# A change to a kernel

A Trainium2 kernel in raw Bass for eight cores. Each change is traced through the code before it is run; then its result is given, and at the end why.

## The inputs

From the reference program:

~~~python
kernel_name = 'mk_decoder_postln_d2_seqx_r8_7922b2'
~~~

The reference program's inputs, by name, type and shape, before any split over the cores:

~~~text
x: float32 [4, 256, 256]
itok_BxS_13_99985: int32 [4, 256]
ctx_2048: float32 [4, 256, 256]
pos_BxS2: int32 [4, 256]
itok_BxS_4096_4607: int32 [4, 256]
L0_attn_W_in: float32 [256, 1024]
L0_attn_conv_w: float32 [512, 1, 3]
L0_attn_conv_b: float32 [512]
L0_attn_W_x: float32 [512, 160]
L0_attn_W_dt: float32 [128, 512]
L0_attn_b_dt: float32 [512]
L0_attn_A_log: float32 [512, 16]
L0_attn_D: float32 [512]
L0_attn_W_out: float32 [512, 256]
L0_ffn_in_gamma: float32 [256]
L0_ffn_in_beta: float32 [256]
L0_ffn_agg_w: float32 [256, 256]
L0_ffn_agg_b: float32 [256]
L0_ffn_pn_gamma: float32 [256]
L0_ffn_pn_beta: float32 [256]
L0_ffn_d1_w: float32 [256, 1024]
L0_ffn_d1_b: float32 [1024]
L0_ffn_d2_w: float32 [1024, 256]
L0_ffn_d2_b: float32 [256]
L0_ffn_bc_w: float32 [256, 256]
L0_ffn_bc_b: float32 [256]
L0_ffn_gate_w: float32 [256, 256]
L0_ffn_gate_b: float32 [256]
L0_ffn_out_gamma: float32 [256]
L0_ffn_out_beta: float32 [256]
L1_attn_in_proj_w: float32 [10304, 256]
L1_attn_conv_w: float32 [6144, 1, 4]
L1_attn_conv_b: float32 [6144]
L1_attn_dt_bias: float32 [64]
L1_attn_A_log: float32 [64]
L1_attn_D: float32 [64]
L1_attn_norm_w: float32 [4096]
L1_attn_out_proj_w: float32 [256, 4096]
L1_xattn_Wq: float32 [2048, 256]
L1_xattn_Wk: float32 [512, 256]
L1_xattn_Wv: float32 [512, 256]
L1_xattn_Wo: float32 [256, 2048]
L1_xattn_q_norm_w: float32 [128]
L1_xattn_k_norm_w: float32 [128]
L1_ffn_router_weight: float32 [8, 256]
L1_ffn_gate_up_proj: float32 [8, 352, 256]
L1_ffn_down_proj: float32 [8, 256, 176]
L1_ffn_sh_gate_w: float32 [704, 256]
L1_ffn_sh_up_w: float32 [704, 256]
L1_ffn_sh_down_w: float32 [256, 704]
L1_ffn_shared_gate_w: float32 [1, 256]
~~~

## The kernel

This version passes the check below. Parts that the changes do not touch are left out, as marked.

~~~python
from contextlib import ExitStack
import numpy as np
import concourse.bass as bass
from concourse import mybir
F32 = mybir.dt.float32
F32R = mybir.dt.float32r
BF16 = mybir.dt.bfloat16
I32 = mybir.dt.int32
U32 = mybir.dt.uint32
ALU = mybir.AluOpType
ACT = mybir.ActivationFunctionType
AX = mybir.AxisListType
P = 128
# ... lines 14 to 16 left out
TOK = SEQ
NT = TOK // P
# ... lines 19 to 21 left out
MC = MI // P
SH, SP, SG, SK, CS = 64, 64, 8, 4, 32
# ... lines 24 to 46 left out
class Link:
    def __init__(self, eng, sem):
        self.eng, self.sem, self.n = eng, sem, 0
# ... lines 50 to 52 left out
    def wait(self, but=0):
        self.eng.wait_ge(self.sem, self.n - but)
# ... lines 55 to 61 left out
def rsqrt_seed(v, link, out, half, sign=1):
# ... lines 63 to 66 left out
def rsqrt_on_vector(v, link, out, var, tmp, eps, scale=1.0):
# ... lines 68 to 73 left out
    rsqrt_seed(v, link, out, half, sign=-1)
# ... lines 75 to 87 left out
        link(v.scalar_tensor_tensor(out=part, in0=part, scalar=-1.0, in1=half, op0=ALU.mult, op1=ALU.mult))
        link(v.scalar_tensor_tensor(out=out, in0=part, scalar=1.5, in1=out, op0=ALU.add, op1=ALU.mult))
# ... lines 90 to 98 left out
        self.feat = sb(name + "_feat", [P, KC, n * P])
        if parts:
            self.hi, self.lo = sb(name + "_hi", [P, KC, n * P], F32R), sb(name + "_lo", [P, KC, n * P], F32R)
class Shared:
    def __init__(self, nc, ctx, out):
        sb = lambda name, shape, dt=F32: ctx.enter_context(nc.sbuf_tensor(name, shape, dt))
# ... lines 105 to 107 left out
        self.own = Tokens(sb, "own", 1, parts=False)
# ... lines 109 to 116 left out
        self.attention = ahead_attention_split(self, ctx)
        self.ident = sb("ident", [P, P])
        self.ones = sb("ones", [P, P])
        self.stats = sb("stats", [P, NT, 6])
# ... lines 121 to 132 stand in the diff
    def tmp(self, n, parts=P):
        return [self.rs_tmp[0:parts, k, 0:n] for k in range(2)]
class PostNorm:
    def __init__(self, sh, tag, x, banks, parts=False, order=(0, 1)):
        self.sh, self.x, self.banks, self.parts, self.order = sh, x, banks, parts, order[0:x.n]
        self.y_ready = sh.sem(f"{tag}_y_ready")
        self.link = sh.sem(f"{tag}_norm_link")
        self.normed = sh.sem(f"{tag}_normed")
        self.turned = sh.sem(f"{tag}_turned")
# ... lines 142 to 144 left out
        tok, sh = self.x.tok, self.sh
# ... lines 146 to 149 left out
    def normalise(self, v, t, rstd):
        tok = self.x.tok
        v.tensor_scalar(tok[:, t, :], tok[:, t, :], self.sh.mean_var[:, t, 0:1], rstd, ALU.subtract, ALU.mult).then_inc(self.normed, 1)
    def vector(self, v, add=None, one_by_one=False):
        sh, tok, n = self.sh, self.x.tok, self.x.n
        link = Link(v, self.link)
# ... lines 156 to 172 left out
        for t in range(n if self.parts else 0):
            part = (slice(None), slice(None), slice(t * P, (t + 1) * P))
            v.wait_ge(self.x_feat_ready, t + 1)
            v.tensor_copy(self.x.hi[part], self.x.feat[part]).then_inc(self.hi_ready, 1)
            v.wait_ge(self.hi_ready, t + 1)
            v.tensor_tensor(self.x.lo[part], self.x.feat[part], self.x.hi[part], ALU.subtract).then_inc(self.lo_ready, 1)
# ... lines 179 to 184 left out
    def turn(self, pe, t):
# ... lines 186 to 189 left out
        mm.then_inc(self.turned, 1)
    def wait_feat(self, eng):
        eng.wait_ge(self.x_feat_ready, self.x.n)
    def wait_parts(self, eng):
        eng.wait_ge(self.lo_ready, self.x.n)
# ... lines 195 to 197 left out
    def take(self, act, t):
        act.wait_ge(self.turned, self.order.index(t) + 1)
        act.activation(self.x.feat[:, :, t * P:(t + 1) * P],
                       self.sh.psum[:, self.banks[t], 0:DM].rearrange("p (c n) -> p c n", c=KC),
                       ACT.Copy).then_inc(self.x_feat_ready, 1)
def columns(table):
    at, out = 0, {}
# ... lines 205 to 213 left out
def stage_mamba(nc, sh, io):
    with ExitStack() as ctx:
        def sb(name, shape, dt=F32):
            return ctx.enter_context(nc.sbuf_tensor(name, shape, dt))
# ... lines 218 to 241 left out
        dt_mm, dt_positive, abs_made, log_done, dt_ready, dtu_ready = (s("m_" + n) for n in (
# ... lines 243 to 246 left out
        y_gated, v_link = s("m_y_gated"), s("m_v_link")
# ... lines 248 to 256 left out
        psum = sh.psum
# ... lines 258 to 266 left out
        DECAY, Y, BC, DT_IN, Z, C = 0, MC, MC, MC + 1, MC + 2, MC + 2
# ... lines 268 to 275 left out
        def _(sp):
# ... lines 277 to 279 left out
            sp.dma_start(sh.all.feat[:, :, :], io["x_feat"]).then_inc(x_loaded, 16)
# ... lines 281 to 303 left out
        def _(pool):
            pool.memset(sh.ones[:, :], 1.0).then_inc(const_made, 1)
# ... lines 306 to 309 left out
            def take_first(q):
# ... lines 311 to 314 left out
                pool.tensor_tensor(w.rest[:, piece], w.rest[:, piece], w.parts[0][:, piece], ALU.subtract).then_inc(rest_made, 1)
            def make_third(q):
# ... lines 317 to 319 left out
                pool.tensor_tensor(w.parts[2][:, piece], w.rest[:, piece], w.parts[1][:, piece], ALU.subtract).then_inc(third_made, 1)
# ... lines 321 to 332 left out
            hi, lo = sh.attention.ctx_parts
# ... lines 334 to 416 left out
        def _(act):
# ... lines 418 to 435 left out
            for h, part in enumerate(HALVES):
                for m in range(part.start, part.stop):
                    act.wait_ge(dt_mm, m + 1)
                    act.activation(soft[:, m, :], psum[:, m, 0:TOK], ACT.Abs,
                                   bias=small[:, col["b_dt"]][:, m:m + 1]).then_inc(abs_made, 1)
# ... lines 441 to 550 left out
        sh.came = norm
        return block
ROPE = HD // 2
KT = 2 * SEQ // P
NS = KT + REP
NTAB = KT + 1
# ... lines 557 to 562 left out
class Rope:
# ... lines 564 to 591 left out
        link(v.scalar_tensor_tensor(out=out[:, :, :], in0=self.cyc[:, :, :], scalar=-(PI_1, PI_2, PI_3)[part],
                                    in1=(out if part else self.arg)[:, :, :], op0=ALU.mult, op1=ALU.add))
# ... lines 594 to 602 left out
    def tables(self, pool):
        pool.wait_ge(self.minus_made, 1)
        for source, cosine in ((self.rem, False), (self.arg, True)):
            pool.wait_ge(self.looked_up, 1 + cosine)
            for which, (c_tab, s_tab) in enumerate((self.q, self.k)):
                w = self.rows[:, 1 + 2 * which:3 + 2 * which, :]
                for half in range(2):
                    row = w[:, half, :] if cosine else (w[:, 0, :] if half else self.minus[:, which, :])
                    tab = (c_tab if cosine else s_tab)[:, :, half, :]
                    src = source[:, 0:KT, :] if which else source[:, KT:NTAB, :]
# ... lines 613 to 615 left out
NB = 2 * SG
NF = SI // P
class Ahead:
    STAGES = ("ids_and_positions", "thought_up", "thought_down", "experts", "thought", "attention_split", "ssd_d", "ssd", "attention", "moe")
    def __init__(self, sh, stage, ctx, side=None):
# ... lines 621 to 628 left out
    def load(self, sp, io):
        for t, source, spread in self.loads:
            src = across(io[source]) if spread else io[source]
# ... lines 632 to 664 left out
    sh.ctx_feat, sh.ctx_own = w.tile("ctx_feat", [P, KC, BATCH, SEQ]), w.tile("ctx_own", [P, KC, SEQ])
# ... lines 666 to 678 left out
def ahead_ssd(sh, ctx):
    w, first = Ahead(sh, "ssd", ctx), Ahead(sh, "ssd_d", ctx)
    w.conv, w.norm_w = w.tile("s_conv", [P, NF + NB, SK + 1]), w.tile("s_norm_w", [P, NF])
    w.w_dt, w.head, w.d = w.tile("s_w_dt", [P, KC, SH]), w.tile("s_head", [SH, 2]), first.tile("s_d", [P, SH], True)
# ... lines 683 to 685 left out
    w.eye_c, w.never_c, w.same_chunk = w.plain("s_eye_c", [P, CS]), w.plain("s_never_c", [P, CS]), w.plain("s_same_chunk", [P, P])
# ... lines 687 to 724 left out
        mm = pe.matmul(out, ones[:, :], src[:, c:c + 1], start=c == 0, stop=c == n - 1)
# ... lines 726 to 730 left out
def stage_token_experts(nc, sh, io):
    FC = SEQ // P
    sh.attention_late = ahead_attention(sh, sh.ctx)
    sh.ssd_ctx = ExitStack()
    sh.ssd = ahead_ssd(sh, sh.ssd_ctx)
    with ExitStack() as ctx:
        def sb(name, shape, dt=F32):
            return ctx.enter_context(nc.sbuf_tensor(name, shape, dt))
# ... lines 739 to 743 left out
        own_ready, v_link = s("e_own_ready"), s("e_v_link")
# ... lines 745 to 749 left out
        psum, ctxw = sh.psum, sh.ctx_feat
# ... lines 751 to 783 left out
        def _(act):
            for j in range(len(steps)):
                act.wait_ge(pre_done, j + 1)
                act.activation(hid[:, j, :], psum[:, j % BANKS, 0:TOK], ACT.Silu).then_inc(silu_done, 1)
# ... lines 788 to 791 left out
        def _(v):
# ... lines 793 to 796 left out
            for e in range(NEX):
                v.tensor_tensor(x_own[:, e, :, :], sh.all.feat[:, :, :], wide(e), ALU.mult).then_inc(own_ready, 1)
# ... lines 799 to 824 left out
        sh.came = norm
        return block
def stage_thought(nc, sh, io):
    HC = FH // P
    with sh.thought_ctx as ctx:
        def sb(name, shape, dt=F32):
            return ctx.enter_context(nc.sbuf_tensor(name, shape, dt))
# ... lines 832 to 846 left out
        v_link = s("f_v_link")
# ... lines 848 to 853 left out
        psum = sh.psum
        last = x.feat[:, :, SEQ - 1]
        SUM, UP, DOWN, MEAN, GATE, BC = 0, 1, 2, 3, 4, 5
# ... lines 857 to 866 left out
        def _(pe):
            sums = lambda out, src: sum_over_partitions(pe, out, sh.ones, src)
            gate = lambda t: psum[:, GATE, t * DM:(t + 1) * DM]
            def beside(n):
# ... lines 871 to 875 left out
                else:
                    pe.matmul(gate(t), sh.ones[0:1, :], a.rows[:, 1, :], start=False, stop=True).then_inc(gate_mm, 1)
# ... lines 878 to 912 left out
        def _(act):
            sh.bring_in(act, ACT.Gelu)
            came.take(act, came.order[1])
            for i in range(K_STEPS):
                act.wait_ge(pre_ready, i + 1)
                act.activation(hid[:, :], pre[:, :], ACT.Gelu).then_inc(gelu_done, 1)
# ... lines 919 to 924 stand in the diff
            link = Link(v, v_link)
            vec = lambda name: small[:, col[name]]
            minus_mean = lambda out, src: v.scalar_tensor_tensor(out=out, in0=total.broadcast_to([P, KC]), scalar=-1.0 / DM,
                                                                 in1=src, op0=ALU.mult, op1=ALU.add)
# ... lines 929 to 999 left out
        sh.came = norm
# ... lines 1001 to 1009 left out
def read_kv(act, sh, bank, sq, first, g, val, done):
# ... lines 1011 to 1013 left out
    act.activation(val[:, g, :, :], kv_tiles(sh, bank)[:, :, HD:2 * HD], ACT.Copy).then_inc(done, 1)
# ... lines 1015 to 1017 left out
        self.sh, self.sq = sh, scratch.rearrange("p (g t n) -> p g t n", g=KVH, t=NT)
        self.mm, self.read = sh.sem("a_ctx_mm"), sh.sem("a_ctx_read")
# ... lines 1020 to 1027 left out
QUAD = P // CS
NEVER = -1e30
NPAIR = NF // 2
HEADS_FIRST = 1
PH = 2 * HPT
HR = SH // SG
NQ = SG
STEPS = HR // PH
BATCH_ROUNDS = 2
# ... lines 1037 to 1040 left out
RING_IN, RING_OUT = 2, 3
WHOLE_STEPS = 6
def ssd_constants(pool, k, tri, const):
    pool.memset(k.same_chunk[:, :], 1.0).then_inc(const, 1)
# ... lines 1045 to 1047 left out
    pool.memset(k.keep[:, 0:TOK:CS], 0.0).then_inc(const, 1)
    pool.affine_select(out=tri[:, :], in_=tri[:, :], compare_op=ALU.is_ge, fill=NEVER, base=0,
                       pattern=[[1, P]], channel_multiplier=-1).then_inc(const, 1)
    same = k.same_chunk[:, :].rearrange("p (c n) -> p c n", c=QUAD)
    pool.affine_select(out=same, in_=same, compare_op=ALU.is_ge, fill=0.0, base=0,
                       pattern=[[-CS, QUAD], [0, CS]], channel_multiplier=1).then_inc(const, 1)
    pool.wait_ge(const, 6)
    pool.affine_select(out=same, in_=same, compare_op=ALU.is_ge, fill=0.0, base=CS - 1,
                       pattern=[[CS, QUAD], [0, CS]], channel_multiplier=-1).then_inc(const, 1)
    for c in range(QUAD):
        own = slice(c * CS, (c + 1) * CS)
        pool.wait_ge(const, 7 + 2 * c)
        pool.tensor_copy(k.eye_c[own, :], k.ident[own, own]).then_inc(const, 1)
        pool.wait_ge(const, 8 + 2 * c)
        pool.tensor_copy(k.never_c[own, :], tri[own, own]).then_inc(const, 1)
    pool.wait_ge(const, 7 + 2 * QUAD)
def stage_ssd(nc, sh, io):
    with sh.ssd_ctx as ctx:
        def sb(name, shape, dt=F32):
            return ctx.enter_context(nc.sbuf_tensor(name, shape, dt))
# ... lines 1068 to 1071 left out
        acum, to_last, dt = (sb("s_" + n, [P, NT, SH]) for n in ("acum", "to_last", "dt"))
        neg_a = sb("s_neg_a", [SH, 1])
        dt_f, a_f, cum_f, last_f = (sb("s_" + n, [SH, TOK]) for n in ("dt_f", "a_f", "cum_f", "last_f"))
        cum_rows = sb("s_cum_rows", [P, 2, NT, CS, HB])
        bc, score = sb("s_bc", [P, 2, 2, TOK]), sb("s_score", [P, 2, NT, CS])
        acc, gate, yg, sq = (sb("s_" + n, [P, 2, 2, TOK]) for n in ("acc", "gate", "yg", "sq"))
        hid = sb("s_hid", [P, 2, NT, F2])
        sq_sum = sb("s_sq_sum", [P, 2, TOK])
        mat = sb("s_mat", [P, 2, NT * HR, P])
        CW = [P, NT, HR, CS]
        minus, score_dt, comp = (sb("s_" + n, CW[:1] + [2] + CW[1:]) for n in ("minus", "score_dt", "comp"))
        seg = sb("s_seg", [P, BATCH_ROUNDS, 2, NT, HR, CS])
        rs = sb("s_rs", [P, NT])
        cum_eye = sb("s_cum_eye", [P, BATCH_ROUNDS, NT, HR, CS])
        cum_dram = nc.dram_tensor("s_cum_dram", [NBATCH, NT, QUAD, CS * HB], F32, kind="Internal").ap()
        s = sh.sem
# ... lines 1088 to 1095 stand in the diff
        tap0, u_done, gate_done, hid_done, w_scaled, sq_done, exp_done, a_link = (s("s_" + n) for n in (
            "tap0", "u_done", "gate_done", "hid_done", "w_scaled", "sq_done", "exp_done", "a_link"))
        minus_done, score_dt_done, comp_done, sq_added, p_link = (s("s_" + n) for n in (
            "minus_done", "score_dt_done", "comp_done", "sq_added", "p_link"))
        x_hi_made, x_lo_made = s("s_x_hi_made"), s("s_x_lo_made")
# ... lines 1101 to 1107 stand in the diff
        X0, Z, HT, Y0, OUT, BC = 0, 2, 3, 4, 6, 7
        bank = lambda b: psum[:, b, :].rearrange("p (a n) -> p a n", a=2)
        flat = lambda ap: ap.rearrange("p a n -> p (a n)")
# ... lines 1111 to 1116 stand in the diff
        is_split = lambda i: WHOLE_STEPS <= i < NPAIR
        def make_w_lo(eng, i, which):
            parts = in_parts(i, which)
            eng.wait_ge(w_hi_made[which], i - WHOLE_STEPS + 1)
            eng.tensor_tensor(parts[:, 1], w_in[:, which, i % RING_IN], parts[:, 0], ALU.subtract).then_inc(w_lo_made[which], 1)
# ... lines 1122 to 1131 stand in the diff
        @block.sync
        def _(sp):
            def load_in(i, which):
                if i >= NPAIR:
                    return
                q, last = i % RING_IN, i - RING_IN
                if is_split(last):
# ... lines 1139 to 1146 left out
            def load_sums(b):
                if b >= 3:
                    sp.wait_ge(seg_done, BATCH_ROUNDS * (b - 1))
                for c in range(QUAD):
                    sp.dma_start(cum_rows[c * CS:(c + 1) * CS, b % 2, :, :, :].rearrange("p t n h -> p t (n h)"),
# ... lines 1152 to 1158 stand in the diff
                                 comp[own, r % 2].rearrange("p t h n -> p (t h) n")).then_inc(blocks_landed, 16)
            for i in range(RING_IN):
                for which in range(2):
                    load_in(i, which)
            for i in range(RING_OUT):
                load_out(i)
            load_in(RING_IN, 0)
            sp.wait_ge(copied, 1)
            for b in range(1, NBATCH):
                sp.dma_start(cum_dram[b].rearrange("t c (n h) -> (c n) t h", h=HB),
                             acum[:, :, b * HB:(b + 1) * HB]).then_inc(cum_stored, 16)
# ... lines 1170 to 1175 stand in the diff
                if i > RING_OUT:
# ... lines 1177 to 1182 stand in the diff
        def _(pe):
            def project(b, weights):
                for f in range(2):
                    for c in range(KC):
                        mm = pe.matmul(bank(b)[:, f, :], weights(f, c), x.feat[:, c, :], start=c == 0, stop=c == KC - 1)
                return mm
            def project_step(i, which, b):
                at_tile = lambda c, f: slice(c * F2 + f * P, c * F2 + (f + 1) * P)
                if not is_split(i):
                    pe.wait_ge(in_loaded[which][i % RING_IN], 16 * (i // RING_IN) + 16)
                    return project(b, lambda f, c: w_in[:, which, i % RING_IN, at_tile(c, f)])
                pe.wait_ge(x_lo_made, 1)
                pe.wait_ge(w_lo_made[which], i - WHOLE_STEPS + 1)
                for f in range(2):
                    for c in range(KC):
                        mm = split_products(pe, bank(b)[:, f, :], [in_parts(i, which)[:, part, at_tile(c, f)] for part in range(2)],
                                            (x.hi[:, c, :], x.lo[:, c, :]), c == 0, c == KC - 1)
# ... lines 1200 to 1206 stand in the diff
            def group_scores(r):
                pe.wait_ge(bc_done, r + 1)
                for t in range(NT):
                    tok = slice(t * P, (t + 1) * P)
                    mm = pe.matmul(psum[:, bc_bank(r), tok], bc[:, r % 2, 0, tok], bc[:, r % 2, 1, tok], start=True, stop=True)
                mm.then_inc(score_mm, 1)
            def turn_sums():
# ... lines 1214 to 1222 stand in the diff
                    pe.wait_ge(copied, 3)
                for t in range(NT):
                    mm = pe.matmul(bank(cum_bank(r))[:, t, :], k.same_chunk[:, :], cum_eye[:, r, t].rearrange("p h n -> p (h n)"),
                                   start=True, stop=True)
                mm.then_inc(spread_mm, 1)
            def turn_hidden(i):
# ... lines 1229 to 1231 left out
                else:
                    pe.wait_ge(seg_done, 1)
# ... lines 1234 to 1237 left out
            def chunk_products(i):
# ... lines 1239 to 1241 left out
                if i >= 2:
                    pe.wait_ge(yg_done, i - 1)
# ... lines 1244 to 1251 left out
                mm.then_inc(y_mm, 1)
            def output(i):
                if i == 0:
                    pe.wait_ge(seg_done, BATCH_ROUNDS)
                pe.wait_ge(w_scaled, 2 * i + 2)
                pe.wait_ge(yg_done, i + 1)
# ... lines 1258 to 1262 left out
            def sum_squares():
# ... lines 1264 to 1266 left out
                for t in range(NT):
                    for n, part in enumerate(parts):
                        mm = pe.matmul(psum[:, BC, t:t + 1], part[:, t * P:(t + 1) * P], sh.ones[:, 0:1], start=n == 0, stop=n == len(parts) - 1)
                mm.then_inc(sum_mm, 1)
            def project_x(i):
                if i < NPAIR:
                    if i >= 2:
# ... lines 1274 to 1302 stand in the diff
                    chunk_products(i - 1)
            k.wait(pe)
# ... lines 1305 to 1312 stand in the diff
        @block.scalar
        def _(act):
            link = Link(act, a_link)
            def last_tap(dst, b, rows, done):
                for f, row in enumerate(rows):
                    w = k.conv[:, row, :]
                    act.activation(dst[:, f, :], bank(b)[:, f, :], ACT.Identity, bias=w[:, SK:SK + 1],
                                   scale=w[:, SK - 1:SK]).then_inc(done, 1)
            def x_tap(i):
                act.wait_ge(x_mm, i + 1)
                if i >= 2:
                    act.wait_ge(ht_mm, i - 1)
                last_tap(acc[:, i % 2], X0 + i % 2, (2 * i, 2 * i + 1), tap0)
            def bc_tap(r):
                act.wait_ge(bc_mm, r + 1)
                if r >= 2:
                    act.wait_ge(score_mm, r - 1)
                last_tap(bc[:, r % 2], bc_bank(r), (NF + r, NF + SG + r), bc_tap0)
            def bc_silu(r):
                act.wait_ge(bc_conv, r + 1)
                act.activation(flat(bc[:, r % 2]), flat(bc[:, r % 2]), ACT.Silu).then_inc(bc_done, 1)
            def exponentials(first, count):
                act.wait_ge(seg_done, first + count)
                slots = seg[:, first % BATCH_ROUNDS:first % BATCH_ROUNDS + count].rearrange("p r a t h n -> p (r a t h n)")
                act.activation(slots, slots, ACT.Exp).then_inc(exp_done, count)
            def make_w_hi(i, which):
                q = i % RING_IN
                act.wait_ge(in_loaded[which][q], 16 * (i // RING_IN) + 16)
                done, slots = ((x_mm, 2), (z_mm, 1))[which]
                if is_split(i - slots):
# ... lines 1343 to 1352 stand in the diff
                        act.wait_ge(y_mm, i - 2)
# ... lines 1354 to 1359 stand in the diff
                        act.activation(w_out[:, q, f, :], w_out[:, q, f, :], ACT.Copy,
                                       scale=k.norm_w[:, 2 * (i - 1) + f:2 * (i - 1) + f + 1]).then_inc(w_scaled, 1)
                if exists(2):
                    act.wait_ge(yg_done, i - 1)
# ... lines 1364 to 1373 stand in the diff
                    if i >= 2:
                        act.wait_ge(yg_done, i - 1)
# ... lines 1376 to 1405 stand in the diff
        @block.gpsimd
        def _(pool):
            link = Link(pool, p_link)
            def spread_d(c):
                part = slice(c * SH // QUAD, (c + 1) * SH // QUAD)
                shape = [P, SH // QUAD, CS]
                pool.tensor_tensor(k.d_eye[:, part, :], k.d[:, part].unsqueeze(2).broadcast_to(shape),
                                   k.eye_c[:, :].unsqueeze(1).broadcast_to(shape), ALU.mult).then_inc(d_spread, 1)
            def take_off(r):
                if r >= 2:
                    pool.wait_ge(seg_done, r - 1)
                never = k.never_c[:, :].unsqueeze(1).unsqueeze(1).broadcast_to(CW)
                pool.tensor_tensor(minus[:, r % 2], never, heads(acum, r), ALU.subtract).then_inc(minus_done, 1)
            def scores_dt(r):
                pool.wait_ge(score_read, r + 1)
                if r >= 2:
                    pool.wait_ge(comp_done, r - 1)
                pool.tensor_tensor(score_dt[:, r % 2], score[:, r % 2].unsqueeze(2).broadcast_to(CW), heads(dt, r),
                                   ALU.mult).then_inc(score_dt_done, 1)
            def combine(r):
                c, e = comp[:, r % 2], seg[:, r % BATCH_ROUNDS]
                pool.wait_ge(exp_done, r + 1)
                pool.wait_ge(score_dt_done, r + 1)
                if r >= 2:
                    wait_blocks(pool, r - 2)
                link(pool.tensor_tensor(c, e[:, 0], e[:, 1], ALU.add))
                link(pool.tensor_tensor(c, c, score_dt[:, r % 2], ALU.mult))
                pool.wait_ge(d_spread, r * HR * QUAD // SH + 1)
                pool.tensor_tensor(c, c, k.d_eye[:, HR * r:HR * (r + 1), :].unsqueeze(1).broadcast_to(CW),
                                   ALU.add).then_inc(comp_done, 1)
            def add_squares(i):
                pool.wait_ge(sq_done, i + 1)
# ... lines 1438 to 1459 stand in the diff
            pool.wait_ge(copied, 1)
# ... lines 1461 to 1474 stand in the diff
            link = Link(v, v_link)
            def convolve(dst, b, rows, done):
                for back in range(1, SK):
                    for f, row in enumerate(rows):
# ... lines 1479 to 1487 left out
            def bc_convolve(r):
                v.wait_ge(bc_tap0, 2 * r + 2)
                convolve(bc[:, r % 2], bc_bank(r), (NF + r, NF + SG + r), bc_conv)
            def read_scores(r):
                v.wait_ge(score_mm, r + 1)
                if r >= 2:
                    v.wait_ge(score_dt_done, r - 1)
                for c in range(QUAD):
                    own = slice(c * CS, (c + 1) * CS)
                    ins = v.tensor_copy(score[own, r % 2, :, :],
                                        psum[own, bc_bank(r), 0:TOK].rearrange("p (t n) -> p t n", t=NT)[:, :, own])
                ins.then_inc(score_read, 1)
            def segments(r):
                b, n = divmod(r, BATCH_ROUNDS)
                if b == 0:
                    v.wait_ge(spread_mm, r + 1)
                    v.wait_ge(copied, 2)
                    cum = bank(cum_bank(r)).rearrange("p t (h n) -> p t h n", h=HR)
                else:
                    v.wait_ge(cum_loaded[b % 2], 16 * QUAD * ((b + 1) // 2))
                    cum = cum_rows[:, b % 2, :, :, n * HR:(n + 1) * HR].rearrange("p t n h -> p t h n")
                v.wait_ge(minus_done, r + 1)
                if r >= BATCH_ROUNDS:
# ... lines 1511 to 1523 stand in the diff
                    v.wait_ge(y_mm, i - 1)
                    v.wait_ge(gate_done, i - 1)
                    if i >= 4:
# ... lines 1527 to 1552 stand in the diff
            v.wait_ge(cum_ready, 1)
            chunks = lambda ap: ap.rearrange("p (c n) -> p c n", n=CS)
# ... lines 1555 to 1561 stand in the diff
            pipeline(NPAIR, step, 2)
            v.wait_ge(sum_mm, 1)
            rsqrt_on_vector(v, link, rs[:, :], psum[:, BC, 0:NT], sh.tmp(NT), 1e-6, scale=1.0 / SI)
            v.wait_ge(out_mm, NPAIR)
# ... lines 1566 to 1568 left out
        sh.came = norm
        return block
def stage_attention(nc, sh, io):
    sh.moe = ahead_moe(sh, sh.ctx)
    with ExitStack() as ctx:
        def sb(name, shape, dt=F32):
            return ctx.enter_context(nc.sbuf_tensor(name, shape, dt))
        (k_cos, k_sin), (q_cos, q_sin) = sh.rope.k, sh.rope.q
        x, own = sh.all, sh.own
# ... lines 1578 to 1587 left out
        neg_max, bias, total, inv = (sb("a_" + n, [P, 2]) for n in ("neg_max", "bias", "total", "inv"))
# ... lines 1589 to 1596 left out
        (ctx_parts_done, k_parts, q_parts, factors_done, k_split, q_split, bias_done, scaled, v_link) = (s("a_" + n) for n in (
            "ctx_parts_done", "k_parts", "q_parts", "factors_done", "k_split", "q_split", "bias_done", "scaled", "v_link"))
        k_sum, k_rot_done, q_rot_done = (s("a_" + n) for n in ("k_sum", "k_rot_done", "q_rot_done"))
        psum = sh.psum
        CTX, X, Q = ContextKV.BANK, 4, 6
        SCORE, K_TURN, Q_TURN, TURN, OUT, PV = 0, 2, 3, 4, 5, 6
# ... lines 1603 to 1615 left out
        def _(pool):
# ... lines 1617 to 1623 left out
            def norm_keys(g, b):
# ... lines 1625 to 1627 left out
                pool.tensor_tensor(flat, flat, rs[:, g, 0:KT].unsqueeze(2).broadcast_to([P, KT, HD]), ALU.mult).then_inc(k_rot_done, 1)
# ... lines 1629 to 1635 left out
        def _(pe):
            def project_x(g):
                if g >= 2:
                    pe.wait_ge(k_parts, g - 1)
                project_kv(pe, sh, X + g % 2, (x.hi, x.lo), g).then_inc(x_mm, 1)
# ... lines 1641 to 1719 left out
        def _(act):
# ... lines 1721 to 1733 left out
            def first_part_k(g):
                act.wait_ge(kt_mm, g + 1)
                act.activation(k_f[0][:, g, :], psum[:, K_TURN, :], ACT.Copy).then_inc(k_hi, 1)
            def first_part_q(g):
                act.wait_ge(qt_mm, g + 1)
                act.activation(q_f[0][:, g, :, :].rearrange("p h n -> p (h n)"), psum[:, Q_TURN, :], ACT.Copy).then_inc(q_hi, 1)
# ... lines 1740 to 1745 left out
            def probs_turned(n):
# ... lines 1747 to 1749 left out
                act.activation(prob_t[:, n % 2, :, :].rearrange("p c n -> p (c n)"), psum[:, TURN, :], ACT.Copy).then_inc(p_turned, 1)
            def attended(n):
# ... lines 1752 to 1754 left out
                act.activation(attn_f[:, n % 2, :], psum[:, PV, 0:P], ACT.Copy).then_inc(attn_read, 1)
# ... lines 1756 to 1774 left out
        def _(v):
# ... lines 1776 to 1787 left out
            def rotate(rot, t2, src, cos, sin, done):
                src = src.rearrange("p t (a n) -> p t a n", a=2)
# ... lines 1790 to 1858 left out
        sh.came = norm
# ... lines 1860 to 1864 left out
def stage_moe(nc, sh, io):
    with ExitStack() as ctx:
        def sb(name, shape, dt=F32):
            return ctx.enter_context(nc.sbuf_tensor(name, shape, dt))
# ... lines 1869 to 1879 left out
        const, r_mm, r_act, v_link = (s("x_" + n) for n in ("const", "r_mm", "r_act", "v_link"))
# ... lines 1881 to 1883 left out
        GU, TURN, OUT, ROUTE = 0, 2, 4, 5
        norm, came = PostNorm(sh, "x", x, banks=(OUT,)), sh.came
        psum = sh.psum
# ... lines 1887 to 1980 left out
    before = nc.snapshot_sems()
    sh.came = None
# ... lines 1983 to 2008 left out
        sh = Shared(nc, ctx, out)
# ... lines 2010 to 2013 left out
def lay_out(i):
# ... lines 2015 to 2038 left out
    conv = np.concatenate([sd("conv_w")[:, 0, :], sd("conv_b")[:, None]], axis=1)
# ... lines 2040 to 2058 left out
def lay_out_core(i, core):
    b, half = divmod(core, PAIR)
    own = slice(half * P, (half + 1) * P)
# ... lines 2062 to 2070 left out
def kernel(**inputs):
# ... lines 2072 to 2077 left out
    io = {n[3:]: nc.dram_tensor(n, a.shape, mybir.dt.from_np(a.dtype), kind="ExternalInput").ap() for n, a in in_maps[0].items()}
# ... lines 2079 to 2082 left out
~~~

## The check

Each version is built for the chip and then run in the instruction-level simulator with its race detector on. The run must end, and the outputs must be finite and agree with the reference within bounds. A version can fail by a data race, a semaphore race, a deadlock, NaN or inf, wrong values, a read of memory that it has not written, or a refusal by the build. The simulator fills memory that was never written with NaN and refuses most reads of bytes that still belong to an earlier tile.

## Change 1, to the kernel above

~~~diff
--- before.py
+++ after.py
@@ -121,12 +121,13 @@
         self.mean_var = sb("mean_var", [P, NT, 2])
         self.rstd = sb("rstd", [P, NT])
         self.rs_tmp = sb("rs_tmp", [P, 2, 16])
-        self.looked_at = sb("looked_at", [P, 1])
+        self.looked_at, self.looks = sb("looked_at", [P, 16]), 0
         self.psum = ctx.enter_context(nc.psum_tensor("psum", [P, 8, 512], F32))
     def sem(self, name):
         return self.nc.alloc_semaphore(name=name)
     def bring_in(self, act, function):
-        act.activation(self.looked_at[:, :], self.ones[:, 0:1], function)
+        act.activation(self.looked_at[:, self.looks:self.looks + 1], self.ones[:, 0:1], function)
+        self.looks = self.looks + 1
     def keep_clock(self, pe, bank, products):
         for _ in range(products):
             pe.matmul(self.psum[:, bank, 0:P], self.ones[:, :], self.ones[:, :], start=True, stop=True)
@@ -919,6 +920,7 @@
                 act.activation(hid_parts[:, :, 0], pre[:, :], ACT.Gelu).then_inc(gelu_done, 1)
             act.wait_ge(gate_mm, NT)
             act.activation(gate[:, :, :].rearrange("p t n -> p (t n)"), psum[:, GATE, :], ACT.Sigmoid).then_inc(gate_ready, 1)
+            sh.bring_in(act, ACT.Exp)
             norm.scalar(act)
         @block.vector
         def _(v):
@@ -1088,8 +1090,8 @@
         in_loaded = [[s(f"s_{n}_loaded{q}") for q in range(RING_IN)] for n in ("x", "z")]
         out_loaded = [s(f"s_out_loaded{q}") for q in range(RING_OUT)]
         cum_stored, cum_loaded = s("s_cum_stored"), [s(f"s_cum_loaded{q}") for q in range(2)]
-        dt_mm, dt_biased, log_done, last_ready, cum_ready, dt_ready, turned, copied = (s("s_" + n) for n in (
-            "dt_mm", "dt_biased", "log_done", "last_ready", "cum_ready", "dt_ready", "turned", "copied"))
+        dt_mm, abs_made, dt_positive, log_done, last_ready, cum_ready, dt_ready, turned, copied = (s("s_" + n) for n in (
+            "dt_mm", "abs_made", "dt_positive", "log_done", "last_ready", "cum_ready", "dt_ready", "turned", "copied"))
         bc_mm, bc_tap0, bc_conv, bc_done, score_mm, score_read = (s("s_" + n) for n in (
             "bc_mm", "bc_tap0", "bc_conv", "bc_done", "score_mm", "score_read"))
         x_mm, z_mm, ht_mm, y_mm, out_mm, sum_mm = (s("s_" + n) for n in ("x_mm", "z_mm", "ht_mm", "y_mm", "out_mm", "sum_mm"))
@@ -1101,7 +1103,7 @@
         w_hi_made, w_lo_made = ([s(f"s_w_{n}_{part}_made") for n in ("x", "z")] for part in ("hi", "lo"))
         eye_made, spread_mm = s("s_eye_made"), s("s_spread_mm")
         blocks_landed, d_spread = s("s_blocks_landed"), s("s_d_spread")
-        conv, yg_done, seg_done, mat_done, v_link = (s("s_" + n) for n in ("conv", "yg_done", "seg_done", "mat_done", "v_link"))
+        conv, yg_done, seg_done, mat_cleared, v_link = (s("s_" + n) for n in ("conv", "yg_done", "seg_done", "mat_cleared", "v_link"))
         norm = PostNorm(sh, "h", x, banks=(4, 5), parts=True)
         context = ContextKV(sh, cum_rows[:, 0].rearrange("p t n h -> p (t n h)"))
         psum = sh.psum
@@ -1111,6 +1113,7 @@
         heads = lambda tile, r: tile[:, :, HR * r:HR * (r + 1)].unsqueeze(3).broadcast_to(CW)
         bc_bank = lambda r: Y0 + r if r < BATCH_ROUNDS else BC
         cum_bank = lambda r: (HT, OUT)[r]
+        sums_bank = lambda n: OUT if n else BC
         block = Programs()
         whole = lambda tile: tile.rearrange("p c n -> p (c n)")
         in_parts = lambda i, which: w_z if which else w_x[:, i % 2]
@@ -1122,10 +1125,7 @@
         def is_early(i):
             return 1 <= i <= EARLY_STEPS
         def wait_blocks(eng, r):
-            if r < BATCH_ROUNDS:
-                eng.wait_ge(mat_done, r + 1)
-            else:
-                eng.wait_ge(blocks_landed, 16 * QUAD * (r - BATCH_ROUNDS + 1))
+            eng.wait_ge(blocks_landed, 16 * QUAD * (r + 1))
         def at(i, lead):
             r, rest = divmod(i + lead, STEPS)
             return [r] if rest == 0 and BATCH_ROUNDS <= r < NQ else []
@@ -1152,7 +1152,10 @@
                                  cum_dram[b, :, c, :].partition_broadcast(CS)).then_inc(cum_loaded[b % 2], 16)
             def place_blocks(r):
                 sp.wait_ge(comp_done, r + 1)
-                sp.wait_ge(y_mm, STEPS * (r - 1))
+                if r < BATCH_ROUNDS:
+                    sp.wait_ge(mat_cleared, BATCH_ROUNDS)
+                else:
+                    sp.wait_ge(y_mm, STEPS * (r - 1))
                 for c in range(QUAD):
                     own = slice(c * CS, (c + 1) * CS)
                     sp.dma_start(mat[own, r % 2, :, own],
@@ -1170,6 +1173,7 @@
             sp.wait_ge(cum_stored, 16 * (NBATCH - 1))
             load_sums(1)
             load_sums(2)
+            place_blocks(0)
             for i in range(RING_IN, NPAIR + 1):
                 load_in(i, 1)
                 load_in(i + 1, 0)
@@ -1177,6 +1181,8 @@
                     load_out(i - 1)
                 if (i - 1) % SB == RING_OUT and 3 <= (i - 1) // SB + 2 < NBATCH:
                     load_sums((i - 1) // SB + 2)
+                if i == RING_IN + 1:
+                    place_blocks(1)
                 if i % STEPS == 0 and BATCH_ROUNDS <= i // STEPS < NQ:
                     place_blocks(i // STEPS)
         @block.tensor
@@ -1200,7 +1206,7 @@
                 return mm
             def project_bc(r):
                 if r == BATCH_ROUNDS:
-                    pe.wait_ge(dt_biased, 1)
+                    pe.wait_ge(copied, 1)
                 elif r > BATCH_ROUNDS:
                     pe.wait_ge(score_read, r)
                 project(bc_bank(r), lambda f, c: k.w_bc[:, f * SG + r, c, :]).then_inc(bc_mm, 1)
@@ -1214,9 +1220,10 @@
                 for n, (src, ready) in enumerate(((cum_f, cum_ready), (last_f, last_ready), (dt_f, dt_ready))):
                     pe.wait_ge(ready, 1)
                     for t in range(NT):
-                        mm = pe.transpose(psum[:, OUT, (n * NT + t) * SH:(n * NT + t + 1) * SH], src[:, t * P:(t + 1) * P],
+                        mm = pe.transpose(psum[:, sums_bank(n), (n * NT + t) * SH:(n * NT + t + 1) * SH], src[:, t * P:(t + 1) * P],
                                           sh.ident[0:SH, 0:SH])
-                mm.then_inc(turned, 1)
+                    if n != 1:
+                        mm.then_inc(turned, 1)
             def spread_sums(r):
                 pe.wait_ge(eye_made, r + 1)
                 if r == 1:
@@ -1274,29 +1281,26 @@
                         pe.wait_ge(conv, i - 1)
                     project_step(i, 0, X0 + i % 2).then_inc(x_mm, 1)
             def step(i, exists):
-                if not is_early(i):
+                if i > 0 and not is_early(i):
                     project_x(i)
-                if i == 0:
-                    turn_sums()
-                for r in at(i, 2 * STEPS):
-                    project_bc(r)
                 if exists(1):
                     turn_hidden(i - 1)
                 if exists(0):
                     if i >= 1:
                         pe.wait_ge(gate_done, i)
                     project_step(i, 1, Z).then_inc(z_mm, 1)
-                if i == 0:
-                    for r in range(BATCH_ROUNDS):
-                        spread_sums(r)
-                        group_scores(r)
+                if i in (1, 2):
+                    group_scores(i)
                 if i == NPAIR + 1:
                     context.tensor(pe, range(HEADS_FIRST))
                     sum_squares()
                 if exists(2):
                     output(i - 2)
+                for r in at(i, 2 * STEPS):
+                    project_bc(r)
                 for r in at(i, 2 * STEPS - 1):
-                    group_scores(r)
+                    if r > BATCH_ROUNDS:
+                        group_scores(r)
                 if is_early(i + 1):
                     project_x(i + 1)
                 if exists(1):
@@ -1305,8 +1309,13 @@
             for c in range(KC):
                 mm = pe.matmul(psum[0:SH, BC, 0:TOK], k.w_dt[:, c, :], x.feat[:, c, :], start=c == 0, stop=c == KC - 1)
             mm.then_inc(dt_mm, 1)
-            for r in range(BATCH_ROUNDS):
-                project_bc(r)
+            project_bc(0)
+            project_x(0)
+            turn_sums()
+            spread_sums(0)
+            group_scores(0)
+            project_bc(1)
+            spread_sums(1)
             pipeline(NPAIR, step, 2)
             context.tensor(pe, range(HEADS_FIRST, KVH))
             norm.tensor(pe, busy=(6, 8), spare=BC)
@@ -1343,10 +1352,8 @@
                     act.wait_ge(done, i - slots + 1)
                 act.activation(in_parts(i, which)[:, 0], w_in[:, which, q], ACT.Copy).then_inc(w_hi_made[which], 1)
             def step(i, exists):
-                if exists(0) and not is_early(i):
+                if exists(0) and i > 0 and not is_early(i):
                     x_tap(i)
-                for r in at(i, 2 * STEPS):
-                    bc_tap(r)
                 if exists(1):
                     act.wait_ge(ht_mm, i)
                     if i >= 3:
@@ -1354,6 +1361,12 @@
                     act.activation(flat(hid[:, (i - 1) % 2]), psum[:, HT, :], ACT.Copy).then_inc(hid_done, 1)
                     if is_split(i + 1):
                         make_w_hi(i + 1, 0)
+                    if i == 1:
+                        bc_silu(1)
+                        bc_tap(BATCH_ROUNDS)
+                    for r in at(i, 2 * STEPS - 1):
+                        if r > BATCH_ROUNDS:
+                            bc_silu(r)
                     q = (i - 1) % RING_OUT
                     act.wait_ge(out_loaded[q], 16 * ((i - 1) // RING_OUT) + 16)
                     for f in range(2):
@@ -1364,10 +1377,9 @@
                     if i >= 4:
                         act.wait_ge(sq_added, i - 2)
                     act.activation(flat(sq[:, i % 2]), flat(yg[:, i % 2]), ACT.Square).then_inc(sq_done, 1)
+                if i == BATCH_ROUNDS:
+                    bc_silu(i)
                 if exists(0):
-                    if i == 0:
-                        for r in range(BATCH_ROUNDS):
-                            exponentials(r, 1)
                     act.wait_ge(conv, i + 1)
                     act.activation(flat(acc[:, i % 2]), flat(acc[:, i % 2]), ACT.Silu).then_inc(u_done, 1)
                     act.wait_ge(z_mm, i + 1)
@@ -1376,30 +1388,36 @@
                     act.activation(flat(gate[:, i % 2]), psum[:, Z, :], ACT.Silu).then_inc(gate_done, 1)
                 if is_split(i + 1):
                     make_w_hi(i + 1, 1)
-                if is_early(i + 1):
+                if i >= 1 and is_early(i + 1):
                     x_tap(i + 1)
+                if i == 1:
+                    act.activation(whole(x.hi), whole(x.feat), ACT.Copy).then_inc(x_hi_made, 1)
+                if i >= BATCH_ROUNDS:
+                    for r in at(i, 2 * STEPS):
+                        bc_tap(r)
                 if i % SB == (2 if i < SB else 1) and (i // SB + 1) * BATCH_ROUNDS < NQ:
                     exponentials((i // SB + 1) * BATCH_ROUNDS, BATCH_ROUNDS)
-                for r in at(i, 2 * STEPS):
-                    bc_silu(r)
             k.wait(act)
-            act.activation(whole(x.hi), whole(x.feat), ACT.Copy).then_inc(x_hi_made, 1)
             link(act.activation(neg_a[:, :], k.head[:, 1:2], ACT.Exp))
             act.wait_ge(dt_mm, 1)
-            act.activation(dt_f[:, :], psum[0:SH, BC, 0:TOK], ACT.Identity, bias=k.head[:, 0:1]).then_inc(dt_biased, 1)
-            act.wait_ge(dt_biased, 1)
-            link(act.activation(a_f[:, :], dt_f[:, :], ACT.Abs))
+            act.activation(a_f[:, :], psum[0:SH, BC, 0:TOK], ACT.Abs, bias=k.head[:, 0:1]).then_inc(abs_made, 1)
+            act.wait_ge(abs_made, 1)
             link(act.activation(a_f[:, :], a_f[:, :], ACT.Exp, scale=-1.0))
             act.activation(a_f[:, :], a_f[:, :], ACT.Ln, bias=1.0).then_inc(log_done, 1)
-            for r in range(BATCH_ROUNDS):
-                bc_tap(r)
+            bc_tap(0)
+            x_tap(0)
+            for n, dst in enumerate((acum, to_last, dt)):
+                act.wait_ge(turned, 1 if n == 0 else 2)
+                act.activation(dst[:, :, :].rearrange("p t h -> p (t h)"), psum[:, sums_bank(n), n * NT * SH:(n + 1) * NT * SH],
+                               ACT.Copy).then_inc(copied, 1)
             sh.bring_in(act, ACT.Silu)
-            act.wait_ge(turned, 1)
-            for n, dst in enumerate((acum, to_last, dt)):
-                act.activation(dst[:, :, :].rearrange("p t h -> p (t h)"), psum[:, OUT, n * NT * SH:(n + 1) * NT * SH],
-                               ACT.Copy).then_inc(copied, 1)
-            for r in range(BATCH_ROUNDS):
-                bc_silu(r)
+            bc_silu(0)
+            sh.bring_in(act, ACT.Exp)
+            exponentials(0, 1)
+            bc_tap(1)
+            exponentials(1, 1)
+            sh.bring_in(act, ACT.Silu)
+            x_tap(1)
             pipeline(NPAIR, step, 2)
             context.scalar(act)
             norm.scalar(act)
@@ -1438,22 +1456,26 @@
                 pool.wait_ge(sq_added, i + 1)
                 pool.tensor_tensor(sq_sum[:, :, :], sq_sum[:, :, :], sq[:, i % 2], ALU.add).then_inc(sq_added, 1)
             def step(i, exists):
+                if is_split(i + 1):
+                    make_w_lo(pool, i + 1, 0)
+                if i == BATCH_ROUNDS:
+                    pool.wait_ge(x_hi_made, 1)
+                    pool.tensor_tensor(whole(x.lo), whole(x.feat), whole(x.hi), ALU.subtract).then_inc(x_lo_made, 1)
+                    scores_dt(i)
                 for r in at(i, STEPS):
                     combine(r)
-                if is_split(i + 1):
-                    make_w_lo(pool, i + 1, 0)
                 if exists(2) and i - 2 < NPAIR - 1:
                     add_squares(i - 2)
                 for r in at(i, 2 * STEPS - 1):
-                    scores_dt(r)
+                    if r > BATCH_ROUNDS:
+                        scores_dt(r)
                 if i in (1, 2):
                     spread_d(QUAD // 2 + i - 1)
                 if i % SB == SB - 1:
                     for r in range((i // SB + 2) * BATCH_ROUNDS, min(NQ, (i // SB + 3) * BATCH_ROUNDS)):
                         take_off(r)
             pool.memset(sq_sum[:, :, :], 0.0).then_inc(sq_added, 1)
-            pool.wait_ge(x_hi_made, 1)
-            pool.tensor_tensor(whole(x.lo), whole(x.feat), whole(x.hi), ALU.subtract).then_inc(x_lo_made, 1)
+            pool.memset(mat[:, 1], 0.0).then_inc(mat_cleared, 1)
             k.first.wait(pool)
             for c in range(QUAD // 2):
                 spread_d(c)
@@ -1461,14 +1483,14 @@
             for r in range(BATCH_ROUNDS):
                 pool.tensor_tensor(cum_eye[:, r], heads(acum, r), k.eye_c[:, :].unsqueeze(1).unsqueeze(1).broadcast_to(CW),
                                    ALU.mult).then_inc(eye_made, 1)
-            for r in range(BATCH_ROUNDS):
                 take_off(r)
             pool.wait_ge(copied, 3)
+            scores_dt(0)
+            combine(0)
             for r in range(BATCH_ROUNDS):
-                scores_dt(r)
-            for r in range(BATCH_ROUNDS):
-                combine(r)
                 take_off(BATCH_ROUNDS + r)
+            scores_dt(1)
+            combine(1)
             pipeline(NPAIR, step, 2)
         @block.vector
         def _(v):
@@ -1511,13 +1533,6 @@
                     v.wait_ge(comp_done, r - BATCH_ROUNDS + 1)
                 v.tensor_tensor(seg[:, n, 0], cum, minus[:, r % 2], ALU.add)
                 v.tensor_tensor(seg[:, n, 1], cum, heads(to_last, r), ALU.add).then_inc(seg_done, 1)
-            def spread_out(r):
-                v.wait_ge(comp_done, r + 1)
-                n = NT * HR
-                same = k.same_chunk[:, :].rearrange("p (c n) -> p c n", c=QUAD).unsqueeze(1).broadcast_to([P, n, QUAD, CS])
-                v.tensor_tensor(mat[:, r % 2].rearrange("p a (c n) -> p a c n", c=QUAD),
-                                comp[:, r % 2].rearrange("p t h n -> p (t h) n").unsqueeze(2).broadcast_to([P, n, QUAD, CS]),
-                                same, ALU.mult).then_inc(mat_done, 1)
             def step(i, exists):
                 b, q = divmod(i, SB)
                 if exists(2):
@@ -1527,26 +1542,33 @@
                         v.wait_ge(out_mm, i - 3)
                         v.wait_ge(sq_done, i - 3)
                     v.tensor_tensor(flat(yg[:, i % 2]), psum[:, Y0 + i % 2, :], flat(gate[:, i % 2]), ALU.mult).then_inc(yg_done, 1)
+                if i == BATCH_ROUNDS:
+                    read_scores(i)
                 if exists(0):
                     v.wait_ge(tap0, 2 * i + 2)
                     convolve(acc[:, i % 2], X0 + i % 2, (2 * i, 2 * i + 1), conv)
-                if 1 <= i <= BATCH_ROUNDS:
-                    spread_out(i - 1)
+                if i == 1:
+                    read_scores(1)
+                if i < BATCH_ROUNDS:
+                    bc_convolve(i + 1)
                 for n in range(BATCH_ROUNDS):
                     if q == (2 if b == 0 else n) and (b + 1) * BATCH_ROUNDS + n < NQ:
                         segments((b + 1) * BATCH_ROUNDS + n)
-                if i == 0:
-                    read_scores(1)
                 for r in at(i, 2 * STEPS):
-                    bc_convolve(r)
+                    if r > BATCH_ROUNDS:
+                        bc_convolve(r)
                 for r in at(i, 2 * STEPS - 1):
-                    read_scores(r)
+                    if r > BATCH_ROUNDS:
+                        read_scores(r)
                 if is_split(i + 1):
                     make_w_lo(v, i + 1, 1)
+            v.memset(mat[:, 0], 0.0).then_inc(mat_cleared, 1)
             k.wait(v)
+            v.wait_ge(abs_made, 1)
+            v.tensor_scalar(dt_f[:, :], psum[0:SH, BC, 0:TOK], k.head[:, 0:1], 0.0, ALU.add, ALU.max).then_inc(dt_positive, 1)
+            v.wait_ge(dt_positive, 1)
             v.wait_ge(log_done, 1)
-            v.scalar_tensor_tensor(out=dt_f[:, :], in0=dt_f[:, :], scalar=0.0, in1=a_f[:, :], op0=ALU.max,
-                                   op1=ALU.add).then_inc(dt_ready, 1)
+            v.tensor_tensor(dt_f[:, :], dt_f[:, :], a_f[:, :], ALU.add).then_inc(dt_ready, 1)
             v.wait_ge(dt_ready, 1)
             link(v.tensor_scalar(a_f[:, :], dt_f[:, :], neg_a[:, 0:1], -1.0, ALU.mult, ALU.mult))
             v.tensor_tensor_scan(cum_f[:, :], k.keep[:, :], a_f[:, :], 0.0, ALU.mult, ALU.add).then_inc(cum_ready, 1)
@@ -1555,7 +1577,6 @@
             v.tensor_tensor(chunks(last_f[:, :]), cum_f[:, CS - 1:TOK:CS].unsqueeze(2).broadcast_to([SH, TOK // CS, CS]),
                             chunks(cum_f[:, :]), ALU.subtract).then_inc(last_ready, 1)
             bc_convolve(0)
-            bc_convolve(1)
             segments(0)
             read_scores(0)
             segments(1)
~~~

### Trace

1. The hunks, in order.
- `looked_at` grows from [P,1] to [P,16], and each `bring_in` writes the next column.
- The thought stage gains `sh.bring_in(act, ACT.Exp)`.
- Semaphores `abs_made`, `dt_positive` and `mat_cleared` appear; `dt_biased` and `mat_done` go.
- `sums_bank` puts the cumulative sums in BC (7) and the other two in OUT (6).
- `wait_blocks` now counts `blocks_landed` from round 0.
- SP: `place_blocks(0)` before its loop, `place_blocks(1)` at i=3.
- PE: new prologue; `project_bc`, `group_scores` moved.
- ACT: softplus from PSUM; taps, copies, silu and exponentials reordered; `x.hi` made in step 1.
- Pool: clears `mat[:,1]`, makes `x.lo` in step 2, new order of rounds 0 and 1.
- Vector: clears `mat[:,0]`; `spread_out` is gone; `dt_f` is computed from PSUM.

2. Sizes. HR = SH // SG = 8. With NQ = 8 rounds, the pairing P = 2·SP gives HPT = 2, PH = 4, STEPS = 2 and NPAIR = 16. So `at(i,4)` gives round 2 at i=0 and 3 at i=2, and `at(i,3)` gives round 2 at i=1 and 3 at i=3. The full definition of HPT is left out.

3. `looked_at`. Column numbers grow by one per call while the kernel is built. Five calls are printed: Gelu and Exp in thought; Silu, Exp and Silu in ssd. Other calls may be left out, so whether the total exceeds 16 cannot be settled from the printed lines. `ones` is filled long before.

4. Softplus. ACT reads BC with bias into `a_f` and raises `abs_made`; vector waits `abs_made`, then reads the same bank. The two reads never overlap, as the Trainium skill's PSUM page requires for one bank and quadrant. The vector result is max(x+b,0); after `dt_positive` and `log_done` it adds ln(1+exp(-|x+b|)). That is softplus. The pointer scalar and `dt_f` both lie on 64 partitions from 0, and only one operand is in PSUM.

5. Could the transposes into BC meet those reads? `turn_sums` n=0 waits `cum_ready`, which follows `dt_ready` and so both reads. `turned` becomes 1 after n=0 and 2 after n=2. ACT waits 1 for column block 0 in BC, then 2 for columns 128–255 and 256–383 in OUT. The next PE write to BC is `project_bc(2)`, behind `copied` 1. `spread_sums(1)` writes OUT behind `copied` 3. Both banks are free by then.

6. Prologue order, searched for a cycle. PE: bc(0), x(0), turns, spread(0), scores(0), bc(1), spread(1). ACT: tap(0), x_tap(0), copies, silu(0), exp(0), tap(1), exp(1), x_tap(1). Vector: `bc_convolve(0)`, segments(0), read_scores(0), segments(1). Scores(0) needs `bc_done` 1, available after the copies. Segments(0) needs `spread_mm` 1 and `minus_done` 1; pool now makes eye(0), minus(0), eye(1), minus(1) after `copied` 1. Exp(0) needs `seg_done` 1, and segments(0) comes before read_scores(0). Exp(1) needs segments(1), fed by spread(1), which only follows bc(1). `x_tap(1)` needs `x_mm` 2, given by `project_x(1)` at the end of PE step 0 when step 1 is early; the value of EARLY_STEPS is left out, but the removed step-0 tap relies on its being at least 1. No cycle.

7. Pool prologue. scores_dt(0) needs `score_read` 1; combine(0) needs `exp_done` 1, `score_dt_done` 1 and `d_spread` 1. take_off(2) and take_off(3) need `seg_done` 1 and 2. scores_dt(1) needs `score_read` 2, from vector step 1. That needs scores(1) in PE step 1, hence silu(1) in ACT step 1, which waits `ht_mm` 1 from turn_hidden(0), issued before scores(1). `bc_convolve(1)` ran in vector step 0. Nothing there waits for pool combine(1).

8. Blocks. Vector and pool each raise `mat_cleared` once; SP waits for 2, so no DMA enters a slot before both clears. Every later round writes the same diagonal blocks, so the zeros persist. PE reaches `mat` through `blocks_landed`, behind SP's wait, which covers the memsets. SP reaches `place_blocks(0)` after `load_sums(2)`; `comp_done` 1 needs nothing SP sends later. At i=3 it waits `comp_done` 2 after load_in(3,1) and load_in(4,0). Round 1 is first needed by chunk_products(2) in PE step 3, whose loads are out by then.

9. Can `blocks_landed >= 64` be met by round 1's increments? `place_blocks(1)` waits `comp_done` 2 and `mat_cleared` 2, neither of which proves round 0 landed. Combine(1) waits no blocks. But combine(1) needs scores(1), in PE step 1; chunk_products(0), which consumes round 0, comes later in that step. So no printed wait orders the two landings. The Trainium skill's DMA page warns that two transfers in flight sharing a semaphore can satisfy an earlier count early. Rounds 2 and 3 of the unchanged loop have the same gap in these waits: `place_blocks(3)` waits `comp_done` 4 and `y_mm` 4, the latter for rounds 0 and 1. In time, round 0 is issued before PE step 1's projections and round 1 several dependent instructions later, so the counts come in order on an ordinary schedule. This remains a possible semaphore race, not a certain one.

10. Rounds 1 and 2 in the pipeline. ACT step 1: silu(1), tap(2), needing `score_mm` 1 and `bc_mm` 3. Vector step 1: convolve(1), read_scores(1), bc_convolve(2). ACT step 2 waits `yg_done` 1, then silu(2). PE step 2: scores(2), then output(0), then bc(3) behind `score_read` 3. Vector step 2 makes yg(0) first, from PE step 1, and then read_scores(2). No wait points backward.

11. Bank 5 holds scores(1), and chunk_products(1) writes it in PE step 2, although its blocks are round 0. Is read_scores(1) over? PE has already waited `score_read` 3 in bc(3), above chunk_products in that step. Bank 4 is covered by `score_read` 1 behind combine(0).

12. Step 3 onward. `bc_tap(3)` at ACT step 2 follows bc(3); bc_convolve(3) is in vector step 2, silu(3) in ACT step 3, scores(3) in PE step 3 after output(1), which needs yg(1), done first in vector step 3. segments(3) in step 2 needs `comp_done` 2, already due. Combine(2) waits 64 and combine(3) waits 128, both issued earlier. The last round, 7, enters bc at i=10, and combine(7) at i=12 falls inside the loop.

13. `x.hi` appears after ACT step 1 and `x.lo` in pool step 2. The first split product is step 6, behind `x_lo_made`. ACT reaches `x.hi` after x_tap(2), itself fed by PE step 1. `d_spread` 3, wanted by combine(4), comes from pool step 1.

14. The early memsets of `mat` run before any printed wait, among the first instructions of vector and pool here. Stage-to-stage ordering and addresses are left out. SP's first `load_in` calls and `memset(sq_sum)` also show no waits in printed lines, but that does not settle it for `mat`; a data race across the boundary stays possible.

15. Weighing. No certain fault is found. The most exposed new access is the block DMA into `mat`, closed against the clears by `sp.wait_ge(mat_cleared, BATCH_ROUNDS)`; its shared landing count is the main doubt, with the stage boundary and the hidden `bring_in` count behind it. The banks and the cross-engine order hold, so a pass is the likelier forecast.

Verdict before the run: it passes the check (chance of passing: 72 in 100).

### Result

The version failed with a semaphore race.

~~~text
SemaphoreRace: SP (I-1910) increments semaphore 163:s_blocks_landed from 64 to 80 and is not ordered after PE (I-2331)'s wait for it >= 64, which can be met by SP (I-1896) (incremented it to 16), SP (I-1897) (incremented it to 32), SP (I-1898) (incremented it to 48), SP (I-1899) (incremented it to 64) and also by SP (I-1897) (incremented it to 32), SP (I-1898) (incremented it to 48), SP (I-1899) (incremented it to 64) and this update: on hardware the wait may pass after either.
~~~

## Trying a fix

Step 9 found this fault: SP's I-1910, round 1's first block DMA, can supply one of the counts in PE's wait for `s_blocks_landed` >= 64 in place of I-1896. `place_blocks` must await the preceding round's landing, which also mends rounds 2 to 7.

~~~diff
--- before.py
+++ after.py
@@ -1153,4 +1153,6 @@
             def place_blocks(r):
                 sp.wait_ge(comp_done, r + 1)
+                if r > 0:
+                    wait_blocks(sp, r - 1)
                 if r < BATCH_ROUNDS:
                     sp.wait_ge(mat_cleared, BATCH_ROUNDS)
~~~

With SP waiting for 64 * r before round r, every increment of that round is ordered after all those counted by the earlier wait, so neither PE nor pool can pass on a mixture. The awaited DMAs are already issued and need nothing later from SP, so no cycle arises. The risk left is a fault hidden behind this one, such as the early clears of `mat` at the stage boundary or the left-out `bring_in` calls. Chance of passing: 84 in 100.

The patched version passed the check.

The pass confirms that the reported race is gone; the patched version was not run on a chip. The patch cures the fault: `wait_blocks(sp, r - 1)` holds each round until the one before has landed. That it "also mends rounds 2 to 7" is not shown: the patch orders those rounds too, but no run reported a race in them, and the starting kernel passed without this wait. It gives up the overlap of two rounds' block transfers, and SP's later loads wait too. "`place_blocks` must await the preceding round's landing" is too strong: an issue ordered after PE's and pool's waits for that round would also be safe.

## Why change 1 failed

What decides the case is that an increment which can meet a wait in place of one that the wait counted has to be ordered after that wait, or after the increments that the wait counted. Round 1's had neither order. The Trainium skill's DMA page gives the ground on the chip: completion is not FIFO per issuing engine, and two DMAs in flight on one semaphore can fill an earlier count.

Before the change, rounds 0 and 1 were guarded by `mat_done`, with no DMA. By that DMA page a chip could be harmed: PE could multiply by blocks of round 0 not yet landed (not run).

The trace in hindsight. Step 9 found the pair and cited the right warning, then dismissed it: "so the counts come in order on an ordinary schedule". The checker asks for an order, not a likely timing, and step 9 had itself written "no printed wait orders the two landings". That sentence was the verdict. Its claim that round 0 is issued before PE step 1's projections also rests on no printed wait: `place_blocks(0)` waits for pool's combine(0), and nothing printed holds those projections for it.

Its comparison with rounds 2 and 3 of the unchanged loop lent false comfort. `place_blocks(3)` waits `y_mm` 4, which chunk_products(3) supplies, while round 2 is first used on PE by chunk_products(4). The starting kernel passed all the same; what protected it there is not settled by the printed lines, so its pass could not vouch for rounds 0 and 1.

Step 15 then counted this lack of order as a doubt. The other suspicions, the stage boundary in step 14 and the `looked_at` columns in step 3, are untouched by the repair, and the patched version, which holds both, passed.

To carry over. When a change lets a second batch of DMAs start on a semaphore whose earlier count is still awaited, look for a wait that orders the second batch's issue after the first batch has fully landed or after the first wait has passed; if none exists and the first wait can also be met by increments of the second batch, forecast the semaphore race, however far apart the issues are.
